# A change to a kernel

A Trainium2 kernel in raw Bass. Each change is traced through the code before it is run; then its result is given, and at the end why.

## The inputs

From the reference program:

~~~python
kernel_name = 'mk_gnn_resnorm_d2_gnn_r8_9ca7ea'
~~~

The reference program's inputs, by name, type and shape:

~~~text
x: float32 [12500, 160]
src: int32 [200000]
dst: int32 [200000]
edge_attr_4: float32 [200000, 4]
node_vec1: float32 [12500, 1]
L0_gnn_wm000: float32 [64, 1, 64]
L0_gnn_wm011: float32 [64, 1, 32]
L0_gnn_wm101: float32 [32, 1, 32]
L0_gnn_wm110: float32 [32, 1, 64]
L0_gnn_lm0: float32 [64, 64]
L0_gnn_lm1: float32 [32, 32]
L0_gnn_wu000: float32 [64, 64, 64]
L0_gnn_wu011: float32 [64, 32, 32]
L0_gnn_wu101: float32 [32, 64, 32]
L0_gnn_wu110: float32 [32, 32, 64]
L0_gnn_lu0: float32 [64, 64]
L0_gnn_lu1: float32 [32, 32]
L1_gnn_Wm_ss: float32 [64, 64]
L1_gnn_Wm_vv: float32 [32, 64]
L1_gnn_Wm_sv: float32 [64, 32]
L1_gnn_Wm_vs: float32 [32, 32]
L1_gnn_Lm_s: float32 [64, 64]
L1_gnn_Lm_v: float32 [32, 32]
L1_gnn_Wu_ss: float32 [64, 64, 64]
L1_gnn_Wu_vv: float32 [32, 32, 64]
L1_gnn_Wu_sv: float32 [64, 32, 32]
L1_gnn_Wu_vs: float32 [32, 64, 32]
L1_gnn_Lu_s: float32 [64, 64]
L1_gnn_Lu_v: float32 [32, 32]
~~~

## The kernel

This version passes the check below. Parts that the changes do not touch are left out, as marked.

~~~python
from contextlib import ExitStack
import concourse.bass as bass
import numpy as np
from concourse import mybir
ALU = mybir.AluOpType
ACT = mybir.ActivationFunctionType
AX_X = mybir.AxisListType.X
F32 = mybir.dt.float32
I32 = mybir.dt.int32
BF16 = mybir.dt.bfloat16
P = 128
S = 64
V = 32
D = S + 3 * V
TILE_NODES = 125
BLOCKS = 17
CAP = BLOCKS * P
REC = 8
COUNT_COLS = 4
COUNT_BUFS = 4
EPS = 1e-5
RAW, DIST, VR, RS = 0, D, 2 * D, 2 * D + V
FEAT = RS + 3 * S
HALF = 2 * D
SS = S * S
KV = 2 * V
MIX = V * KV
VV = V * V
QC = VV // P
ROUND = 1024
R0, R1 = SS // ROUND, MIX // ROUND
RS_ALL = R0 + R1
USES = R0 + 3 * R1
def used(r):
    return r + 1 if r < R0 else R0 + 3 * (r + 1 - R0)
class Named:
    pass
def layer_scales(layer):
    i3 = 1.0 / np.sqrt(3.0)
    if layer == 0:
        m, f0, f1 = 1.0 / np.sqrt(S + V), 1.0 / np.sqrt(S * S + V * V), 1.0 / np.sqrt(2 * S * V)
        return dict(m_ss=m, m_vv=i3 * m, m_sv=m, m_vs=m, l_s=S ** -0.5, l_v=V ** -0.5,
                    u_ss=f0, u_vv=i3 * f0, u_sv=f1, u_vs=f1)
    return dict(m_ss=S ** -0.5, m_vv=i3 * V ** -0.5, m_sv=S ** -0.5, m_vs=V ** -0.5,
                l_s=S ** -0.5, l_v=V ** -0.5, u_ss=1.0 / S, u_vv=i3 / V,
                u_sv=(S * V) ** -0.5, u_vs=(S * V) ** -0.5)
def build(nc, x, src, dst, attr, weights, out, tiles=None):
    N = x.shape[0]
    E = src.shape[0]
    NT = N // TILE_NODES
    assert NT * TILE_NODES == N and NT % 2 == 0
    COLS = -(-E // P)
    LAST = E - (P - 1) * COLS
    GROUP = COUNT_COLS * COUNT_BUFS
    STEPS = -(-COLS // GROUP)
    W = STEPS * GROUP
    SPILL0 = NT * CAP
    SLOTS = SPILL0 + COLS * P
    FILL = next(k for k in range(256, 0, -1) if SLOTS // P % k == 0)
    FILLS = SLOTS // P // FILL
    assert FILLS * FILL * P == SLOTS and 0 < LAST <= COLS and (COUNT_COLS + 1) * NT <= 512
    TRASH = N
    tiles = tiles or NT
    slots = nc.dram_tensor("slots", [SLOTS, REC], F32).ap()
    x_mid = nc.dram_tensor("x_mid", [N, D], F32).ap()
    ZROWS = -(-(N + P) // P) * P
    spill_sums = nc.dram_tensor("spill_sums", [ZROWS, FEAT], F32).ap()
    with ExitStack() as whole:
        def sb(name, shape, dt=F32, ctx=whole):
            return ctx.enter_context(nc.sbuf_tensor(name, shape, dt))
        def sem(name):
            return whole.enter_context(nc.semaphore(name))
        def bank(name, n=1):
            return whole.enter_context(nc.psum_tensor(name, [P, 512 * n], F32))
# ... lines 75 to 78 left out
        VRT = slice(2 * D, 2 * D + TILE_NODES)
        ident = sb("ident", [P, P])
        after = sb("after", [P, P])
        ones_f = sb("ones_f", [P, P])
        node_iota_i = sb("node_iota_i", [P, TILE_NODES], I32)
        node_iota = sb("node_iota", [P, TILE_NODES])
# ... lines 85 to 118 left out
        so.after = sb("after_bf", [P, P], BF16, early)
        so.ones = sb("ones_bf", [P, P], BF16, early)
        so.onehot = sb("bucket_onehot", [P, 2, COUNT_COLS + 1, NT], BF16, early)
        so.pick = sb("pick", [P, 2, COUNT_COLS, NT], F32, early)
        so.before = sb("before", [P, 2, NT], F32, early)
# ... lines 124 to 128 left out
        recs = [sb(f"recs{b}", [P, BLOCKS, REC]) for b in range(2)]
        feat = [sb(f"feat{b}", [P, BLOCKS, FEAT]) for b in range(2)]
        onehot = [sb(f"onehot{b}", [P, BLOCKS, TILE_NODES]) for b in range(2)]
# ... lines 132 to 138 left out
        q3 = sb("q3", [P, 3 * VV])
        ys_t = sb("ys_t", [P, TILE_NODES])
        v_t = sb("v_t", [3 * V, TILE_NODES])
        work = sb("work", [P, 3 * ROUND])
        q = sb("q", [P, V * V])
        q_t = sb("q_t", [P, V * V // P, TILE_NODES])
        upd = sb("upd", [P, D])
# ... lines 146 to 158 left out
        hot, counted, ranking, ranked, packed = sem("hot"), sem("counted"), sem("ranking"), sem("ranked"), sem("packed")
# ... lines 160 to 163 left out
        HM = TILE_NODES
        def layer_sems(layer):
            s = {}
            for n in ("hot", "vr_mul", "vr", "scaled", "edges_done", "z_out", "turned", "turned_out", "agg",
                      "y_out", "y_turned", "y_turned_out", "prods", "prods_used", "upd", "q_mul", "q_add",
                      "q_ready", "q_turned", "q_turned_out", "lin", "lin_out", "h_part", "h_ready", "squares",
                      "deviation", "inverse", "normed",
                      "sp_rec", "sp_x", "sp_link", "sp_diag", "sp_keys", "sp_feat", "sp_sum", "sp_idx",
                      "sp_old", "sp_new", "sp_put", "sp_zero", "sp_zeroed", "sp_done"):
                s[n] = sem(f"{n}_l{layer}")
            for n in ("rec_in", "gathered", "x_in", "stored", "spill_in"):
                s[n] = [sem(f"{n}{b}_l{layer}") for b in range(2)]
            return s
        LS = [layer_sems(layer) for layer in range(2)]
        block = whole.enter_context(nc.Block())
        def sweep(eng, step):
            step(0, 0, 0, True, True, False)
            step(1, 0, 1, True, True, True)
            step(2, 1, 0, True, True, True)
            with eng.Fori(1, tiles // 2 - 1) as i:
                step(2 * i + 1, i, 1, True, True, True)
                step(2 * i + 2, i + 1, 0, True, True, True)
            step(tiles - 1, tiles // 2 - 1, 1, False, True, True)
            step(tiles, tiles // 2, 0, False, False, True)
        def following(half, b):
            return (half, 1) if b == 0 else (half + 1, 0)
        def at_least(t, n):
            return not isinstance(t, int) or t >= n
        @block.sync
        def _(sp):
# ... lines 194 to 218 left out
            for layer in range(2):
# ... lines 220 to 236 left out
                def load_records(t, b, s=s):
                    sp.dma_start(recs[b][:, :, :], slots[bass.ds(t * CAP, CAP), :].rearrange("(p k) c -> p k c", k=BLOCKS)
                                 ).then_inc(s["rec_in"][b], 16)
                def load_spill_sums(t, b, s=s):
                    with sp.If(n_spill > 0):
                        sp.dma_start(spill_in[b][0:HM, :], spill_sums[bass.ds(t * HM, HM), :]).then_inc(s["spill_in"][b], 16)
                def step(t, half, b, prep, edges, nodes, s=s, table=table, to=to):
                    if prep:
                        if at_least(t, 1):
                            sp.wait_ge(s["scaled"], BLOCKS * t)
                            sp.wait_ge(s["vr"], t)
                        load_records(t + 1, 1 - b)
                    if edges:
                        if at_least(t, 1):
                            sp.wait_ge(s["edges_done"], t)
                        if at_least(t, 2):
                            sp.wait_ge(s["h_ready"], t - 1)
                            sp.wait_ge(s["q_mul"], t - 1)
                        sp.dma_start(xt[b][0:HM, :], table[bass.ds(t * HM, HM), :]).then_inc(s["x_in"][b], 16)
                    if prep:
                        load_spill_sums(t + 1, 1 - b)
                    if at_least(t, 2):
                        sp.wait_ge(s["normed"], t - 1)
                        sp.dma_start(to[bass.ds((t - 2) * HM, HM), :], res[b][0:HM, :]).then_inc(s["stored"][b], 16)
# ... lines 261 to 268 left out
        def _(g):
# ... lines 270 to 280 left out
            g.affine_select(after[:, :], ones_f[:, :], [[1, P]], ALU.is_gt, 0.0, base=0, channel_multiplier=-1).then_inc(iotas, 1)
            g.affine_select(ident[:, :], ones_f[:, :], [[1, P]], ALU.is_equal, 0.0, base=0, channel_multiplier=-1).then_inc(iotas, 1)
            last_slot = g.to_reg(SLOTS - 1)
            def carry():
                g.sem_inc(dma_go, 1)
# ... lines 286 to 301 left out
            for layer in range(2):
                s = LS[layer]
                table = x if layer == 0 else x_mid
                if layer == 1:
                    for b in range(2):
                        g.wait_ge(LS[0]["stored"][b], 16 * (tiles // 2))
                with g.If(n_spill > 0):
                    n_zero = -(-(ZROWS // P * FEAT) // (BLOCKS * FEAT))
                    g.wait_ge(s["sp_zeroed"], 16 * n_zero)
                    with g.Fori(0, n_spill) as k:
                        g.wait_ge(s["sp_rec"], 16 * k + 16)
                        carry()
                        g.indirect_dma_start(out=feat[1][:, 0, 0:D], out_offset=None, in_=table[:, :],
                                             in_offset=bass.IndirectOffsetOnAxis(ap=spill_rec[:, 0:1].bitcast(I32), axis=0)
                                             ).then_inc(s["sp_x"], 16)
                        g.wait_ge(s["sp_idx"], k + 1)
                        carry()
                        g.indirect_dma_start(out=spill_rows[:, :], out_offset=None, in_=spill_sums[:, :],
                                             in_offset=bass.IndirectOffsetOnAxis(ap=spill_idx[:, :], axis=0)
                                             ).then_inc(s["sp_old"], 16)
                        g.wait_ge(s["sp_new"], 2 * k + 2)
                        carry()
                        g.indirect_dma_start(out=spill_sums[:, :], out_offset=bass.IndirectOffsetOnAxis(ap=spill_idx[:, :], axis=0),
                                             in_=spill_rows[:, :], in_offset=None).then_inc(s["sp_put"], 16)
                    g.wait_ge(s["sp_put"], 16 * n_spill)
                g.nop().then_inc(s["sp_done"], 1)
                def gather(half, b, free, s=s, table=table):
                    if free is not None:
                        g.wait_ge(s["edges_done"], free)
                    g.wait_ge(s["rec_in"][b], 16 * half + 16)
                    carry()
                    for k in range(BLOCKS):
                        g.indirect_dma_start(out=feat[b][:, k, RAW:RAW + D], out_offset=None, in_=table[:, :],
                                             in_offset=bass.IndirectOffsetOnAxis(ap=recs[b][:, k, 0:1].bitcast(I32), axis=0)
                                             ).then_inc(s["gathered"][b], 16)
                def vector_products(n, nb, nh, s=s):
                    g.wait_ge(s["x_in"][nb], 16 * nh + 16)
                    g.wait_ge(s["y_out"], 4 * n + 4)
                    g.wait_ge(s["q_ready"], n)
                    g.tensor_tensor(q3[0:HM, :].rearrange("p (i u v) -> p i u v", i=3, u=V),
                                    xt[nb][0:HM, S:D].rearrange("p (u i) -> p i u", i=3).unsqueeze(3).broadcast_to([HM, 3, V, V]),
                                    yv[nb][0:HM, :, 0:V].unsqueeze(2).broadcast_to([HM, 3, V, V]), ALU.mult).then_inc(s["q_mul"], 1)
                def step(t, half, b, prep, edges, nodes, s=s):
                    if prep:
                        gather(*following(half, b), t if at_least(t, 1) else None)
                    if nodes:
                        vector_products(t - 1, 1 - b, half if b == 1 else half - 1)
                gather(0, 0, None)
                sweep(g, step)
        @block.vector
        def _(ve):
            ve.memset(so.empty[:, :, :], 0.0).then_inc(empty_made, 1)
            ve.wait_ge(empty_made, 1)
            ve.memset(so.empty[:, :, 1:2], -1.0).then_inc(empty_made, 1)
            for layer in range(2):
                for z in (wt[layer].bil[:, :], wt[layer].lin0[:, :], wt[layer].lin1[:, :]):
                    last = ve.memset(z, 0.0)
            last.then_inc(w_zeroed, 1)
            ve.memset(eps_col[:, :], EPS)
            ve.memset(so.onehot[:, :, :, :], 0.0)
            ve.memset(so.before[:, :, :], 0.0)
            ve.memset(so.spills[:, :, :], 0.0)
            ve.memset(so.ones_row[:, :], 1.0)
            ve.memset(so.rec[:, :, :, :], 0.0).then_inc(consts, 1)
            ve.wait_ge(iotas, 4)
            ve.tensor_copy(so.iota[:, :], so.iota_i[:, :])
            ve.tensor_copy(trash[:, :], trash_i[:, :])
            ve.tensor_copy(node_iota[:, :], node_iota_i[:, :]).then_inc(consts, 1)
            ve.wait_ge(edges_in, 16 * 6)
            n = 0
            def chain(ins):
                nonlocal n
                n += 1
                ins.then_inc(keyed, 1)
                ve.wait_ge(keyed, n)
            bk, lo, tmp = so.bucket[:, :], so.local[:, :], so.tmp[:, :]
            chain(ve.tensor_copy(so.src[:, :], so.src_i[:, :]))
            chain(ve.tensor_scalar(tmp, so.src[:, :], 0.5, 1.0 / TILE_NODES, ALU.add, ALU.mult))
            chain(ve.tensor_scalar(so.bucket_i[:, :], tmp, -0.5, None, ALU.add))
            chain(ve.tensor_copy(bk, so.bucket_i[:, :]))
            chain(ve.scalar_tensor_tensor(lo, bk, -float(TILE_NODES), so.src[:, :], ALU.mult, ALU.add))
            chain(ve.tensor_scalar(tmp, lo, 0.0, None, ALU.is_lt))
            chain(ve.tensor_tensor(bk, bk, tmp, ALU.subtract))
            chain(ve.tensor_scalar(tmp, lo, float(TILE_NODES), None, ALU.is_ge))
            chain(ve.tensor_tensor(bk, bk, tmp, ALU.add))
            chain(ve.scalar_tensor_tensor(lo, bk, -float(TILE_NODES), so.src[:, :], ALU.mult, ALU.add))
            chain(ve.tensor_copy(so.spill_row[:, :], so.spill_row_i[:, :]))
            chain(ve.tensor_scalar(tmp, bk, float(NT), float(1 << 20), ALU.is_ge, ALU.mult))
            chain(ve.scalar_tensor_tensor(so.base[:, :], bk, float(CAP), tmp, ALU.mult, ALU.add))
            ve.nop().then_inc(keys_ready, 1)
            with ve.Fori(0, STEPS) as i:
                for b in range(COUNT_BUFS):
# ... lines 394 to 398 left out
                    ve.tensor_tensor(hots, so.bucket[:, bass.ds(o, COUNT_COLS)].unsqueeze(2).broadcast_to([P, COUNT_COLS, NT]),
                                     so.iota[:, :].unsqueeze(1).broadcast_to([P, COUNT_COLS, NT]), ALU.is_equal).then_inc(hot, 1)
                    ve.wait_ge(counted, c + 1)
                    def link(ins):
                        nonlocal m
                        m += 1
                        ins.then_inc(ranking, 1)
                        ve.wait_ge(ranking, 10 * c + m)
# ... lines 407 to 420 left out
                    ve.wait_ge(scattered[b], 16 * COUNT_COLS * i)
                    ve.tensor_tensor(so.slot[:, b, :], pl[1], pl[3], ALU.add).then_inc(ranked, 1)
            ve.wait_ge(spills_turned, 1)
            ve.tensor_reduce(most[0:1, :], small_ps[0:1, 0:P], AX_X, ALU.max).then_inc(keyed, 1)
            ve.wait_ge(keyed, n + 1)
            ve.tensor_copy(spill_blocks[0:1, :], most[0:1, :]).then_inc(flag_ready, 1)
# ... lines 427 to 439 left out
            for layer in range(2):
                s = LS[layer]
                SPILL_LINKS = 16
                with ve.If(n_spill > 0):
                    if layer == 1:
                        ve.wait_ge(LS[0]["edges_done"], tiles)
                    else:
                        ve.wait_ge(sort_done, 1)
                    ve.memset(feat[0][:, :, :], 0.0).then_inc(s["sp_zero"], 1)
                    with ve.Fori(0, n_spill) as k:
                        m = 0
                        def link(ins, s=s, k=k):
                            nonlocal m
                            m += 1
                            ins.then_inc(s["sp_link"], 1)
                            ve.wait_ge(s["sp_link"], SPILL_LINKS * k + m)
                        f = feat[1][:, 0, :]
                        key, c8 = spill_rec[:, 6:7], [spill_key[:, j:j + 1] for j in range(8)]
                        ve.wait_ge(s["sp_rec"], 16 * k + 16)
                        link(ve.tensor_scalar(c8[0], spill_rec[:, 1:2], 0.0, None, ALU.is_ge))
                        link(ve.tensor_scalar(c8[1], c8[0], 1.0, None, ALU.subtract))
                        link(ve.scalar_tensor_tensor(c8[2], key, c8[0], c8[1], ALU.mult, ALU.add))
                        ve.tensor_scalar(spill_same[:, 0, :], ident[:, :], c8[2], None, ALU.mult).then_inc(s["sp_diag"], 1)
                        ve.wait_ge(s["sp_keys"], k + 1)
                        link(ve.tensor_scalar(spill_same[:, 1, :], small_ps[:, 0:P], c8[2], None, ALU.is_equal))
                        link(ve.tensor_tensor(spill_same[:, 0, :], spill_same[:, 1, :], after[:, :], ALU.mult))
                        link(ve.tensor_reduce(c8[3], spill_same[:, 0, :], AX_X, ALU.add))
                        link(ve.tensor_scalar(c8[4], c8[3], 0.0, None, ALU.is_equal))
                        link(ve.tensor_tensor(c8[4], c8[4], c8[0], ALU.mult))
                        link(ve.tensor_tensor(c8[5], key, trash[:, :], ALU.subtract))
                        link(ve.tensor_tensor(c8[6], c8[5], c8[4], ALU.mult))
                        ve.tensor_tensor(spill_idx[:, :], c8[6], trash[:, :], ALU.add).then_inc(s["sp_idx"], 1)
                        ve.wait_ge(s["sp_x"], 16 * k + 16)
                        vec = f[:, S:D].rearrange("p (u i) -> p u i", i=3)
                        link(ve.tensor_scalar(f[:, DIST:DIST + D], f[:, 0:D], spill_rec[:, 5:6], None, ALU.mult))
                        link(ve.tensor_scalar(f[:, VR:VR + V], vec[:, :, 0], spill_rec[:, 2:3], None, ALU.mult))
                        link(ve.scalar_tensor_tensor(f[:, VR:VR + V], vec[:, :, 1], spill_rec[:, 3:4], f[:, VR:VR + V], ALU.mult, ALU.add))
                        link(ve.scalar_tensor_tensor(f[:, VR:VR + V], vec[:, :, 2], spill_rec[:, 4:5], f[:, VR:VR + V], ALU.mult, ALU.add))
                        for i in range(3):
                            rs = ve.tensor_scalar(f[:, RS + S * i:RS + S * i + S], f[:, 0:S], spill_rec[:, 2 + i:3 + i], None, ALU.mult)
                            if i < 2:
                                link(rs)
                        rs.then_inc(s["sp_feat"], 1)
                        assert m == SPILL_LINKS
                        ve.wait_ge(s["sp_sum"], k + 1)
                        ve.wait_ge(s["sp_old"], 16 * k + 16)
                        ve.tensor_tensor(spill_rows[:, 0:HALF], spill_rows[:, 0:HALF], sum_lo[:, 0:HALF], ALU.add).then_inc(s["sp_new"], 1)
                        ve.tensor_tensor(spill_rows[:, HALF:FEAT], spill_rows[:, HALF:FEAT], sum_hi[:, 0:FEAT - HALF], ALU.add).then_inc(s["sp_new"], 1)
                ve.wait_ge(s["sp_done"], 1)
                def prepare(t, half, b, free, s=s):
                    ve.wait_ge(s["rec_in"][b], 16 * half + 16)
                    if at_least(t, 2):
                        ve.wait_ge(s["edges_done"], t - 1)
                    ve.tensor_tensor(onehot[b][:, :, :], recs[b][:, :, 1:2].broadcast_to([P, BLOCKS, HM]),
                                     node_iota[:, :].unsqueeze(1).broadcast_to([P, BLOCKS, HM]), ALU.is_equal).then_inc(s["hot"], 1)
                    ve.wait_ge(s["gathered"][b], 16 * BLOCKS * half + 16 * BLOCKS)
                    if free is not None:
                        ve.wait_ge(*free)
                    vr = work[:, 0:BLOCKS * 3 * V].rearrange("p (k u i) -> p k u i", u=V, i=3)
                    ve.tensor_tensor(vr, feat[b][:, :, S:D].rearrange("p k (u i) -> p k u i", i=3),
                                     recs[b][:, :, 2:5].unsqueeze(2).broadcast_to([P, BLOCKS, V, 3]), ALU.mult).then_inc(s["vr_mul"], 1)
                    ve.wait_ge(s["vr_mul"], t + 1)
                    ve.tensor_reduce(feat[b][:, :, VR:VR + V], vr, AX_X, ALU.add).then_inc(s["vr"], 1)
                def step(t, half, b, prep, edges, nodes, s=s):
                    if not nodes:
                        prepare(t + 1, *following(half, b), (s["vr"], t + 1))
                        return
                    n, nb, nh = t - 1, 1 - b, (half if b == 1 else half - 1)
                    X = xt[nb][0:HM, :]
                    ve.wait_ge(s["x_in"][nb], 16 * nh + 16)
                    if at_least(n, 1) and at_least(t, 2):
                        ve.wait_ge(s["upd"], RS_ALL * n)
                    else:
                        ve.wait_ge(s["vr"], 2)
                    ve.wait_ge(s["h_part"], 3 * n)
                    ve.wait_ge(s["y_out"], 4 * n + 4)
                    for r in range(R0):
                        ve.wait_ge(s["prods"], RS_ALL * n + r + 1)
                        if r >= 2:
                            ve.wait_ge(s["upd"], RS_ALL * n + r - 1)
                        wk = work[0:HM, ROUND * (r % 2):ROUND * (r % 2) + ROUND].rearrange("p (w u) -> p w u", u=S)
                        ve.tensor_tensor(wk, prods_ps[r % 2][0:HM, :].rearrange("p (w u) -> p w u", u=S),
                                         X[:, 0:S].unsqueeze(1).broadcast_to([HM, ROUND // S, S]), ALU.mult).then_inc(s["prods_used"], 1)
                        ve.wait_ge(s["prods_used"], USES * n + used(r))
                        ve.tensor_reduce(upd[0:HM, ROUND // S * r:ROUND // S * (r + 1)], wk, AX_X, ALU.add).then_inc(s["upd"], 1)
                    if at_least(t, 2):
                        normalise(t - 2, half - 1, b, s)
                    if prep:
                        prepare(t + 1, *following(half, b), (s["upd"], RS_ALL * n + R0))
                    ve.wait_ge(s["q_mul"], n + 1)
                    ve.wait_ge(s["q_turned"], 2 * n)
                    ve.tensor_tensor(q[0:HM, :], q3[0:HM, 0:VV], q3[0:HM, VV:2 * VV], ALU.add).then_inc(s["q_add"], 1)
                    ve.wait_ge(s["q_add"], n + 1)
                    ve.tensor_tensor(q[0:HM, :], q[0:HM, :], q3[0:HM, 2 * VV:3 * VV], ALU.add).then_inc(s["q_ready"], 1)
                    wk = work[0:HM, :].rearrange("p (i w k) -> p i w k", i=3, k=KV)
                    upd1 = upd[0:HM, S:D].rearrange("p (w i) -> p i w", i=3)
                    for r in range(R0, R0 + R1):
                        ve.wait_ge(s["prods"], RS_ALL * n + r + 1)
                        if prep and r == R0:
                            ve.wait_ge(s["vr"], t + 2)
                        else:
                            ve.wait_ge(s["upd"], RS_ALL * n + r)
                        for i in range(3):
                            ve.tensor_tensor(wk[:, i, :, :], prods_ps[r % 2][0:HM, :].rearrange("p (w k) -> p w k", k=KV),
                                             yv[nb][0:HM, i, :].unsqueeze(1).broadcast_to([HM, ROUND // KV, KV]), ALU.mult).then_inc(s["prods_used"], 1)
                        ve.wait_ge(s["prods_used"], USES * n + used(r))
                        w0 = ROUND // KV * (r - R0)
                        ve.tensor_reduce(upd1[:, :, w0:w0 + ROUND // KV], wk, AX_X, ALU.add).then_inc(s["upd"], 1)
                    ve.wait_ge(s["lin_out"], 2 * n + 2)
                    ve.wait_ge(s["normed"], n)
                    ve.scalar_tensor_tensor(h[0:HM, :], X, 2.0, lin[0:HM, :], ALU.mult, ALU.add).then_inc(s["h_part"], 1)
                    ve.wait_ge(s["upd"], RS_ALL * n + RS_ALL)
                    ve.wait_ge(s["h_part"], 3 * n + 1)
                    ve.tensor_tensor(h[0:HM, :], h[0:HM, :], upd[0:HM, :], ALU.add).then_inc(s["h_part"], 1)
                    ve.wait_ge(s["h_part"], 3 * n + 2)
                    ve.tensor_reduce(stats[0:HM, 0:1], h[0:HM, :], AX_X, ALU.add).then_inc(s["h_part"], 1)
                    ve.wait_ge(s["h_part"], 3 * n + 3)
                    ve.tensor_scalar(stats[0:HM, 1:2], stats[0:HM, 0:1], -1.0 / D, None, ALU.mult).then_inc(s["h_ready"], 1)
                def normalise(n, half, b, s):
                    ve.wait_ge(s["deviation"], n + 1)
                    ve.wait_ge(s["stored"][b], 16 * half)
                    ve.reciprocal(stats[0:HM, 4:5], stats[0:HM, 3:4]).then_inc(s["inverse"], 1)
                    ve.wait_ge(s["inverse"], n + 1)
                    ve.tensor_scalar(res[b][0:HM, :], h[0:HM, :], stats[0:HM, 1:2], stats[0:HM, 4:5], ALU.add, ALU.mult
                                     ).then_inc(s["normed"], 1)
                prepare(0, 0, 0, None)
                sweep(ve, step)
                normalise(tiles - 1, tiles // 2 - 1, 1, s)
        @block.tensor
        def _(te):
            te.wait_ge(iotas, 9)
            te.wait_ge(consts, 1)
            with te.Fori(0, STEPS) as i:
                for b in range(COUNT_BUFS):
                    te.wait_ge(hot, COUNT_BUFS * i + b + 1)
                    cnt = (sum_lo, sum_hi)[b % 2][:, 0:(COUNT_COLS + 1) * NT]
                    hots = so.onehot[:, b % 2, :, :].rearrange("p j b -> p (j b)")
                    te.matmul(cnt, so.after[:, :], hots, start=True, stop=False)
                    for c in range(1, COUNT_COLS + 1):
                        mm = te.matmul(cnt[:, c * NT:], so.ones[:, :], hots[:, 0:(COUNT_COLS + 1 - c) * NT],
                                       start=False, stop=(c == COUNT_COLS))
                    mm.then_inc(counted, 1)
            te.wait_ge(ranked, COUNT_BUFS * STEPS)
# ... lines 583 to 586 left out
            for layer in range(2):
                s, w = LS[layer], wt[layer]
                with te.If(n_spill > 0):
                    with te.Fori(0, n_spill) as k:
                        te.wait_ge(s["sp_diag"], k + 1)
                        te.matmul(small_ps[:, 0:P], ones_f[:, :], spill_same[:, 0, :], start=True, stop=True).then_inc(s["sp_keys"], 1)
                        te.wait_ge(s["sp_feat"], k + 1)
                        te.matmul(sum_lo[:, 0:HALF], spill_same[:, 1, :], feat[1][:, 0, 0:HALF], start=True, stop=True)
                        te.matmul(sum_hi[:, 0:FEAT - HALF], spill_same[:, 1, :], feat[1][:, 0, HALF:FEAT],
                                  start=True, stop=True).then_inc(s["sp_sum"], 1)
                te.wait_ge(s["sp_done"], 1)
                def sum_edges(t, half, b, ks, s=s):
                    for k in ks:
                        if k == 0:
                            te.wait_ge(s["hot"], t + 1)
                            te.wait_ge(s["vr"], t + 1)
                        te.wait_ge(s["scaled"], BLOCKS * t + k + 1)
                        lhs = onehot[b][:, k, :]
                        te.matmul(sum_lo[0:HM, 0:HALF], lhs, feat[b][:, k, 0:HALF], start=(k == 0), stop=(k == BLOCKS - 1))
                        mm = te.matmul(sum_hi[0:HM, 0:FEAT - HALF], lhs, feat[b][:, k, HALF:FEAT], start=(k == 0), stop=(k == BLOCKS - 1))
                        if k == 0:
                            with te.If(n_spill > 0):
                                te.wait_ge(s["spill_in"][b], 16 * half + 16)
                                te.matmul(sum_lo[0:HM, 0:HALF], ident[0:HM, 0:HM], spill_in[b][0:HM, 0:HALF], start=False, stop=False)
                                te.matmul(sum_hi[0:HM, 0:FEAT - HALF], ident[0:HM, 0:HM], spill_in[b][0:HM, HALF:FEAT], start=False, stop=False)
                        if k == BLOCKS - 1:
                            mm.then_inc(s["edges_done"], 1)
                def step(t, half, b, prep, edges, nodes, s=s, w=w):
                    def some_edges(k0, k1):
                        if edges:
                            sum_edges(t, half, b, range(k0, k1))
# ... lines 618 to 622 left out
                    idn = ident[0:HM, 0:HM]
                    def turn_q(part):
                        for c in range(QC // 2):
                            mm = te.transpose(turn_ps[:, HM * c:HM * c + HM], q[0:HM, P * (c + part * QC // 2):P * (c + part * QC // 2 + 1)], idn)
                        mm.then_inc(s["q_turned"], 1)
                    def bilinear(r):
                        if r >= 2:
                            te.wait_ge(s["prods_used"], USES * n + used(r - 2))
                        elif at_least(n, 1) and at_least(t, 2):
                            te.wait_ge(s["prods_used"], USES * n - USES + used(r + RS_ALL - 2))
                        for hh in range(2):
                            c = ROUND * r + 512 * hh
                            rows = slice(S, P) if c < SS else slice(0, P)
                            mm = te.matmul(prods_ps[r % 2][0:HM, 512 * hh:512 * hh + 512], ys_t[rows, :], w.bil[rows, c:c + 512],
                                           start=True, stop=True)
                        mm.then_inc(s["prods"], 1)
# ... lines 639 to 643 left out
                    te.transpose(small_ps[0:V, VRT], sums[0:HM, 4 * P:FEAT], idn).then_inc(s["turned"], 1)
                    some_edges(0, 2)
                    te.wait_ge(s["turned_out"], 2 * n + 2)
                    te.matmul(small_ps[0:HM, D:D + S], sums_t[:, 0:HM], w.msg0[:, :], start=True, stop=False)
                    te.matmul(small_ps[0:HM, D:D + S], vr_t[:, :], w.msg_vr[:, :], start=False, stop=True)
                    for i in range(3):
                        mm = te.matmul(small_ps[0:HM, D + S + V * i:D + S + V * i + V], sums_t[:, HM * (i + 1):HM * (i + 2)], w.msg1[:, :],
                                       start=True, stop=True)
                    mm.then_inc(s["agg"], 1)
                    some_edges(2, 3)
                    te.wait_ge(s["y_out"], 4 * n + 4)
                    te.transpose(turn_ps[:, 0:HM], ys[nb][0:HM, :], idn)
                    te.transpose(turn_ps[0:3 * V, HM:2 * HM], yx[nb][0:HM, :], idn).then_inc(s["y_turned"], 1)
                    some_edges(3, 4)
                    te.wait_ge(s["y_turned_out"], 2 * n + 2)
                    bilinear(0)
                    bilinear(1)
                    some_edges(4, 6)
                    bilinear(2)
                    some_edges(6, 8)
                    bilinear(3)
                    some_edges(8, 12)
                    bilinear(4)
                    some_edges(12, 14)
                    te.wait_ge(s["q_ready"], n + 1)
                    turn_q(0)
                    some_edges(14, 16)
                    te.wait_ge(s["q_turned_out"], 2 * n + 1)
                    turn_q(1)
                    some_edges(16, BLOCKS)
                    bilinear(5)
                    te.wait_ge(s["q_turned_out"], 2 * n + 2)
                    te.matmul(small_ps[0:HM, S:D], v_t[:, :], w.lin1[:, :], start=True, stop=True)
                    te.matmul(small_ps[0:HM, 0:S], ys_t[:, :], w.lin0[:, :], start=True, stop=False)
                    for c in range(QC):
                        mm = te.matmul(small_ps[0:HM, 0:S], q_t[:, c, :], w.vv[:, c, :], start=False, stop=(c == QC - 1))
                    mm.then_inc(s["lin"], 1)
                sweep(te, step)
        @block.scalar
        def _(ac):
            ac.wait_ge(keys_ready, 1)
            with ac.Fori(0, STEPS) as i:
                for b in range(COUNT_BUFS):
                    o = (COUNT_BUFS * i + b) * COUNT_COLS
                    cols = bass.ds(o, COUNT_COLS)
                    ac.wait_ge(scattered[b], 16 * COUNT_COLS * i)
                    ac.copy(so.rec[:, b, :, 0:1].bitcast(I32), so.dst_i[:, cols].unsqueeze(2)).then_inc(packed, 1)
                    ac.copy(so.rec[:, b, :, 1:2], so.local[:, cols].unsqueeze(2)).then_inc(packed, 1)
                    ac.copy(so.rec[:, b, :, 2:6], so.attr[:, bass.ds(o * 4, COUNT_COLS * 4)].rearrange("p (j f) -> p j f", f=4)
                            ).then_inc(packed, 1)
                    ac.copy(so.rec[:, b, :, 6:7], so.src[:, cols].unsqueeze(2)).then_inc(packed, 1)
            for layer in range(2):
                s = LS[layer]
                def deviation(n, s=s):
                    ac.wait_ge(s["h_ready"], n + 1)
                    ac.activation(sq[0:HM, :], h[0:HM, :], ACT.Square, bias=stats[0:HM, 1:2], accum_out=stats[0:HM, 2:3]).then_inc(s["squares"], 1)
                    ac.wait_ge(s["squares"], n + 1)
                    ac.activation(stats[0:HM, 3:4], stats[0:HM, 2:3], ACT.Sqrt, bias=eps_col[0:HM, :], scale=1.0 / D).then_inc(s["deviation"], 1)
                def scale_edges(t, half, b, ks, s=s):
                    for k in ks:
                        if k == 0:
                            ac.wait_ge(s["gathered"][b], 16 * BLOCKS * half + 16 * BLOCKS)
                        f = feat[b][:, k, :]
                        ac.activation(f[:, DIST:DIST + D], f[:, RAW:RAW + D], ACT.Copy, scale=recs[b][:, k, 5:6])
                        for i in range(3):
                            last = ac.activation(f[:, RS + S * i:RS + S * i + S], f[:, RAW:RAW + S], ACT.Copy, scale=recs[b][:, k, 2 + i:3 + i])
                        last.then_inc(s["scaled"], 1)
                EARLY = BLOCKS - 3
                def linear_part(n, s=s):
                    ac.wait_ge(s["lin"], n + 1)
                    ac.wait_ge(s["h_part"], 3 * n)
                    ac.copy(lin[0:HM, 0:S], small_ps[0:HM, 0:S]).then_inc(s["lin_out"], 1)
                    ac.copy(lin[0:HM, S:D].rearrange("p (u i) -> p u i", i=3),
                            small_ps[0:HM, S:D].rearrange("p (i u) -> p u i", i=3)).then_inc(s["lin_out"], 1)
                def step(t, half, b, prep, edges, nodes, s=s):
                    def scale_next(k0, k1):
                        if prep:
                            scale_edges(t + 1, *following(half, b), range(k0, k1))
                    if not nodes:
                        scale_edges(t, half, b, range(EARLY, BLOCKS))
                        scale_next(0, EARLY)
                        return
                    n, nb, nh = t - 1, 1 - b, (half if b == 1 else half - 1)
                    ac.wait_ge(s["x_in"][nb], 16 * nh + 16)
                    if at_least(t, 3):
                        ac.wait_ge(s["y_turned"], n - 1)
                        ac.wait_ge(s["prods_used"], USES * (n - 1))
                        ac.wait_ge(s["q_mul"], n - 1)
                    xv = xt[nb][0:HM, S:D].rearrange("p (u i) -> p i u", i=3)
                    ac.copy(ys[nb][0:HM, 0:S], xt[nb][0:HM, 0:S]).then_inc(s["y_out"], 1)
                    ac.copy(yx[nb][0:HM, :].rearrange("p (i u) -> p i u", i=3), xv)
                    ac.copy(yv[nb][0:HM, :, V:KV], xv).then_inc(s["y_out"], 1)
                    ac.wait_ge(s["edges_done"], n + 1)
                    lo = sum_lo[0:HM, 0:HALF].rearrange("p (c f) -> p c f", c=2)
                    groups = sums[0:HM, P:4 * P].rearrange("p (i f) -> p i f", i=3)
                    ac.copy(sums[0:HM, 0:P].rearrange("p (c f) -> p c f", c=2), lo[:, :, 0:S]).then_inc(s["z_out"], 1)
                    ac.copy(groups[:, :, S:P].rearrange("p i (c u) -> p i c u", c=2),
                            lo[:, :, S:D].rearrange("p c (u i) -> p i c u", i=3)).then_inc(s["z_out"], 1)
                    ac.copy(groups[:, :, 0:S], sum_hi[0:HM, V:V + 3 * S].rearrange("p (i f) -> p i f", i=3)).then_inc(s["z_out"], 1)
                    ac.copy(sums[0:HM, 4 * P:FEAT], sum_hi[0:HM, 0:V]).then_inc(s["z_out"], 1)
                    if at_least(t, 2):
                        linear_part(t - 2)
                    ac.wait_ge(s["turned"], n + 1)
                    ac.copy(sums_t[:, :], turn_ps[:, 0:4 * HM]).then_inc(s["turned_out"], 1)
                    ac.copy(vr_t[:, :], small_ps[0:V, VRT]).then_inc(s["turned_out"], 1)
                    ac.wait_ge(s["agg"], n + 1)
                    ac.copy(ys[nb][0:HM, S:2 * S], small_ps[0:HM, D:D + S]).then_inc(s["y_out"], 1)
                    ac.copy(yv[nb][0:HM, :, 0:V], small_ps[0:HM, D + S:2 * D].rearrange("p (i u) -> p i u", i=3)).then_inc(s["y_out"], 1)
                    ac.wait_ge(s["y_turned"], n + 1)
                    ac.copy(ys_t[:, :], turn_ps[:, 0:HM]).then_inc(s["y_turned_out"], 1)
                    ac.copy(v_t[:, :], turn_ps[0:3 * V, HM:2 * HM]).then_inc(s["y_turned_out"], 1)
                    if edges:
                        scale_edges(t, half, b, range(EARLY, BLOCKS))
                    if at_least(t, 2):
                        deviation(t - 2)
                    for part, (k0, k1) in enumerate(((0, 8), (8, 10))):
                        scale_next(k0, k1)
                        ac.wait_ge(s["q_turned"], 2 * n + part + 1)
                        ac.copy(q_t[:, QC // 2 * part:QC // 2 * (part + 1), :], turn_ps[:, 0:QC // 2 * HM].rearrange("p (c n) -> p c n", n=HM)
                                ).then_inc(s["q_turned_out"], 1)
                    scale_next(10, EARLY)
                scale_edges(0, 0, 0, range(0, EARLY))
                sweep(ac, step)
                linear_part(tiles - 1)
                deviation(tiles - 1)
_WEIGHTS = {
    "m_ss": ("L0_gnn_wm000", "L1_gnn_Wm_ss"), "m_vv": ("L0_gnn_wm110", "L1_gnn_Wm_vv"),
    "m_sv": ("L0_gnn_wm011", "L1_gnn_Wm_sv"), "m_vs": ("L0_gnn_wm101", "L1_gnn_Wm_vs"),
    "lm_s": ("L0_gnn_lm0", "L1_gnn_Lm_s"), "lm_v": ("L0_gnn_lm1", "L1_gnn_Lm_v"),
    "lu_s": ("L0_gnn_lu0", "L1_gnn_Lu_s"), "lu_v": ("L0_gnn_lu1", "L1_gnn_Lu_v"),
    "u_ss": ("L0_gnn_wu000", "L1_gnn_Wu_ss"), "u_sv": ("L0_gnn_wu011", "L1_gnn_Wu_sv"),
    "u_vs": ("L0_gnn_wu101", "L1_gnn_Wu_vs"), "u_vv": ("L0_gnn_wu110", "L1_gnn_Wu_vv"),
}
def laid_out(name, a):
    if name in ("u_ss", "u_vs"):
        a = a.transpose(1, 2, 0)
        return np.ascontiguousarray(a.reshape(S, SS) if name == "u_ss" else a)
    if name == "u_sv":
        return np.ascontiguousarray(a.transpose(0, 2, 1))
    if name == "u_vv":
        return np.ascontiguousarray(a.reshape(V * V, S))
    return np.ascontiguousarray(a.reshape(-1, a.shape[-1]))
def kernel(**inputs):
    import concourse.bacc as bacc
    from concourse.bass_utils import run_bass_kernel_spmd
    nc = bacc.Bacc("TRN2", target_bir_lowering=False, num_devices=1)
    arrays = {}
    def given(name, a):
        arrays[name] = a
        return nc.dram_tensor(name, a.shape, mybir.dt.from_np(a.dtype), kind="ExternalInput").ap()
# ... lines 794 to 799 left out
    out = nc.dram_tensor("out", inputs["x"].shape, F32, kind="ExternalOutput").ap()
# ... lines 801 to 804 left out
~~~

## The check

Each version is built for the chip and then run in the instruction-level simulator with its race detector on. The run must end, and the outputs must be finite and agree with the reference within bounds. A version can fail by a data race, a semaphore race, a deadlock, NaN or inf, wrong values, a read of memory that it has not written, or a refusal by the build. The simulator fills memory that was never written with NaN and refuses most reads of bytes that still belong to an earlier tile. The race detector takes semaphore waits and drains, with what follows from them, as order. Queue order serves between TensorE's matmuls and transposes, except in the row-tile case below; on another engine it does not order a compute instruction's write after an earlier compute instruction's read, whatever the distance. It also counts as data races, when nothing orders them, two engines on one PSUM bank and 32-partition quadrant, reads included; two matmuls from different row tiles of one tiling mode into one bank and quadrant; and two Pool instructions in which different Q7 cores both read or both write the same 16 partitions, the cores being counted from each operand's start partition. A wait on an engine's compute instruction covers its earlier compute instructions. Most reads of SBUF or PSUM bytes last written under another tensor's name are refused, padding included.

## Change 1, to the kernel above

~~~diff
--- before.py
+++ after.py
@@ -334,19 +334,37 @@
                         g.indirect_dma_start(out=feat[b][:, k, RAW:RAW + D], out_offset=None, in_=table[:, :],
                                              in_offset=bass.IndirectOffsetOnAxis(ap=recs[b][:, k, 0:1].bitcast(I32), axis=0)
                                              ).then_inc(s["gathered"][b], 16)
-                def vector_products(n, nb, nh, s=s):
+                def vector_products(n, vrs, nb, nh, s=s):
                     g.wait_ge(s["x_in"][nb], 16 * nh + 16)
                     g.wait_ge(s["y_out"], 4 * n + 4)
                     g.wait_ge(s["q_ready"], n)
+                    g.wait_ge(s["vr"], vrs)
                     g.tensor_tensor(q3[0:HM, :].rearrange("p (i u v) -> p i u v", i=3, u=V),
                                     xt[nb][0:HM, S:D].rearrange("p (u i) -> p i u", i=3).unsqueeze(3).broadcast_to([HM, 3, V, V]),
                                     yv[nb][0:HM, :, 0:V].unsqueeze(2).broadcast_to([HM, 3, V, V]), ALU.mult).then_inc(s["q_mul"], 1)
+                    g.wait_ge(s["q_mul"], n + 1)
+                    g.wait_ge(s["q_turned"], 2 * n)
+                    g.tensor_tensor(q[0:HM, :], q3[0:HM, 0:VV], q3[0:HM, VV:2 * VV], ALU.add).then_inc(s["q_add"], 1)
+                    g.wait_ge(s["q_add"], n + 1)
+                    g.tensor_tensor(q[0:HM, :], q[0:HM, :], q3[0:HM, 2 * VV:3 * VV], ALU.add).then_inc(s["q_ready"], 1)
+                def vr_products(t, half, b, after_q, s=s):
+                    g.wait_ge(s["gathered"][b], 16 * BLOCKS * half + 16 * BLOCKS)
+                    if after_q:
+                        g.wait_ge(s["q_ready"], t - 1)
+                    elif t > 0:
+                        g.wait_ge(s["vr"], t)
+                    g.tensor_tensor(q3[:, 0:BLOCKS * 3 * V].rearrange("p (k u i) -> p k u i", u=V, i=3),
+                                    feat[b][:, :, S:D].rearrange("p k (u i) -> p k u i", i=3),
+                                    recs[b][:, :, 2:5].unsqueeze(2).broadcast_to([P, BLOCKS, V, 3]), ALU.mult).then_inc(s["vr_mul"], 1)
                 def step(t, half, b, prep, edges, nodes, s=s):
                     if prep:
                         gather(*following(half, b), t if at_least(t, 1) else None)
                     if nodes:
-                        vector_products(t - 1, 1 - b, half if b == 1 else half - 1)
+                        vector_products(t - 1, t + 1 if edges else t, 1 - b, half if b == 1 else half - 1)
+                    if prep:
+                        vr_products(t + 1, *following(half, b), nodes)
                 gather(0, 0, None)
+                vr_products(0, 0, 0, False)
                 sweep(g, step)
         @block.vector
         def _(ve):
@@ -486,31 +504,26 @@
                         ve.tensor_tensor(spill_rows[:, 0:HALF], spill_rows[:, 0:HALF], sum_lo[:, 0:HALF], ALU.add).then_inc(s["sp_new"], 1)
                         ve.tensor_tensor(spill_rows[:, HALF:FEAT], spill_rows[:, HALF:FEAT], sum_hi[:, 0:FEAT - HALF], ALU.add).then_inc(s["sp_new"], 1)
                 ve.wait_ge(s["sp_done"], 1)
-                def prepare(t, half, b, free, s=s):
+                def one_hot(t, half, b, s=s):
                     ve.wait_ge(s["rec_in"][b], 16 * half + 16)
                     if at_least(t, 2):
                         ve.wait_ge(s["edges_done"], t - 1)
                     ve.tensor_tensor(onehot[b][:, :, :], recs[b][:, :, 1:2].broadcast_to([P, BLOCKS, HM]),
                                      node_iota[:, :].unsqueeze(1).broadcast_to([P, BLOCKS, HM]), ALU.is_equal).then_inc(s["hot"], 1)
-                    ve.wait_ge(s["gathered"][b], 16 * BLOCKS * half + 16 * BLOCKS)
-                    if free is not None:
-                        ve.wait_ge(*free)
-                    vr = work[:, 0:BLOCKS * 3 * V].rearrange("p (k u i) -> p k u i", u=V, i=3)
-                    ve.tensor_tensor(vr, feat[b][:, :, S:D].rearrange("p k (u i) -> p k u i", i=3),
-                                     recs[b][:, :, 2:5].unsqueeze(2).broadcast_to([P, BLOCKS, V, 3]), ALU.mult).then_inc(s["vr_mul"], 1)
+                def sum_vr(t, b, s=s):
                     ve.wait_ge(s["vr_mul"], t + 1)
-                    ve.tensor_reduce(feat[b][:, :, VR:VR + V], vr, AX_X, ALU.add).then_inc(s["vr"], 1)
+                    ve.tensor_reduce(feat[b][:, :, VR:VR + V], q3[:, 0:BLOCKS * 3 * V].rearrange("p (k u i) -> p k u i", u=V, i=3),
+                                     AX_X, ALU.add).then_inc(s["vr"], 1)
                 def step(t, half, b, prep, edges, nodes, s=s):
+                    if prep:
+                        one_hot(t + 1, *following(half, b))
                     if not nodes:
-                        prepare(t + 1, *following(half, b), (s["vr"], t + 1))
+                        sum_vr(t + 1, 1 - b)
                         return
                     n, nb, nh = t - 1, 1 - b, (half if b == 1 else half - 1)
                     X = xt[nb][0:HM, :]
                     ve.wait_ge(s["x_in"][nb], 16 * nh + 16)
-                    if at_least(n, 1) and at_least(t, 2):
-                        ve.wait_ge(s["upd"], RS_ALL * n)
-                    else:
-                        ve.wait_ge(s["vr"], 2)
+                    ve.wait_ge(s["upd"], RS_ALL * n)
                     ve.wait_ge(s["h_part"], 3 * n)
                     ve.wait_ge(s["y_out"], 4 * n + 4)
                     for r in range(R0):
@@ -525,20 +538,12 @@
                     if at_least(t, 2):
                         normalise(t - 2, half - 1, b, s)
                     if prep:
-                        prepare(t + 1, *following(half, b), (s["upd"], RS_ALL * n + R0))
-                    ve.wait_ge(s["q_mul"], n + 1)
-                    ve.wait_ge(s["q_turned"], 2 * n)
-                    ve.tensor_tensor(q[0:HM, :], q3[0:HM, 0:VV], q3[0:HM, VV:2 * VV], ALU.add).then_inc(s["q_add"], 1)
-                    ve.wait_ge(s["q_add"], n + 1)
-                    ve.tensor_tensor(q[0:HM, :], q[0:HM, :], q3[0:HM, 2 * VV:3 * VV], ALU.add).then_inc(s["q_ready"], 1)
+                        sum_vr(t + 1, 1 - b)
                     wk = work[0:HM, :].rearrange("p (i w k) -> p i w k", i=3, k=KV)
                     upd1 = upd[0:HM, S:D].rearrange("p (w i) -> p i w", i=3)
                     for r in range(R0, R0 + R1):
                         ve.wait_ge(s["prods"], RS_ALL * n + r + 1)
-                        if prep and r == R0:
-                            ve.wait_ge(s["vr"], t + 2)
-                        else:
-                            ve.wait_ge(s["upd"], RS_ALL * n + r)
+                        ve.wait_ge(s["upd"], RS_ALL * n + r)
                         for i in range(3):
                             ve.tensor_tensor(wk[:, i, :, :], prods_ps[r % 2][0:HM, :].rearrange("p (w k) -> p w k", k=KV),
                                              yv[nb][0:HM, i, :].unsqueeze(1).broadcast_to([HM, ROUND // KV, KV]), ALU.mult).then_inc(s["prods_used"], 1)
@@ -562,7 +567,8 @@
                     ve.wait_ge(s["inverse"], n + 1)
                     ve.tensor_scalar(res[b][0:HM, :], h[0:HM, :], stats[0:HM, 1:2], stats[0:HM, 4:5], ALU.add, ALU.mult
                                      ).then_inc(s["normed"], 1)
-                prepare(0, 0, 0, None)
+                one_hot(0, 0, 0)
+                sum_vr(0, 0)
                 sweep(ve, step)
                 normalise(tiles - 1, tiles // 2 - 1, 1, s)
         @block.tensor
@@ -658,19 +664,19 @@
                     te.wait_ge(s["y_turned_out"], 2 * n + 2)
                     bilinear(0)
                     bilinear(1)
-                    some_edges(4, 6)
+                    some_edges(4, 5)
                     bilinear(2)
-                    some_edges(6, 8)
+                    some_edges(5, 7)
                     bilinear(3)
-                    some_edges(8, 12)
+                    some_edges(7, 9)
                     bilinear(4)
-                    some_edges(12, 14)
+                    some_edges(9, 12)
                     te.wait_ge(s["q_ready"], n + 1)
                     turn_q(0)
-                    some_edges(14, 16)
+                    some_edges(12, 14)
                     te.wait_ge(s["q_turned_out"], 2 * n + 1)
                     turn_q(1)
-                    some_edges(16, BLOCKS)
+                    some_edges(14, BLOCKS)
                     bilinear(5)
                     te.wait_ge(s["q_turned_out"], 2 * n + 2)
                     te.matmul(small_ps[0:HM, S:D], v_t[:, :], w.lin1[:, :], start=True, stop=True)
@@ -756,12 +762,11 @@
                         scale_edges(t, half, b, range(EARLY, BLOCKS))
                     if at_least(t, 2):
                         deviation(t - 2)
-                    for part, (k0, k1) in enumerate(((0, 8), (8, 10))):
+                    for part, (k0, k1) in enumerate(((0, EARLY), (EARLY, EARLY))):
                         scale_next(k0, k1)
                         ac.wait_ge(s["q_turned"], 2 * n + part + 1)
                         ac.copy(q_t[:, QC // 2 * part:QC // 2 * (part + 1), :], turn_ps[:, 0:QC // 2 * HM].rearrange("p (c n) -> p c n", n=HM)
                                 ).then_inc(s["q_turned_out"], 1)
-                    scale_next(10, EARLY)
                 scale_edges(0, 0, 0, range(0, EARLY))
                 sweep(ac, step)
                 linear_part(tiles - 1)
~~~

### Trace

1. The diff, in order.
 - Pool: `vector_products` gains `vrs`, a wait on `vr`, and both adds into `q` (`q_add`, `q_ready`). New `vr_products` writes `q3[:, 0:1632]` from `feat`/`recs` and increments `vr_mul`. Pool `step` and prologue call them.
 - Vector: `prepare` splits into `one_hot` (start of step) and `sum_vr` (reads `q3`, writes `feat` VR, increments `vr`). The `work` waits change, and the adds into `q` go.
 - Tensor: edge blocks are spread differently between `bilinear` and `turn_q`.
 - Scalar: `scale_next` ranges become (0,14) and (14,14); the trailing call goes.

2. Shapes. S=64, V=32, D=160, VV=1024, so `q3` is [128, 3072] fp32. The vr product needs 17·3·32 = 1632 columns, which fits. All 128 partitions of those columns are written by `vr_products` before `sum_vr` reads them, so partitions 125..127 are not read unwritten. Operands are SBUF fp32 with partition plus three dims, the same rank as the `i u v` product already on Pool. No Pool operand is in PSUM. All Pool operands start at partition 0, so each Q7 core keeps its own 16 partitions.

3. First trips on Pool. `gather(0,0,None)`, then `vr_products(0,0,0,False)`: waits `gathered[0]` ≥ 272, and t=0 needs no further wait. `vr_mul`=1. Vector: `one_hot(0)`, `sum_vr(0,0)` waits `vr_mul` ≥ 1, `vr`=1. Step 0: Pool gathers tile 1 into buffer 1, then `vr_products(1,0,1,False)` waits `vr` ≥ 1, so the reduce of tile 0 has finished reading `q3`. Vector: `one_hot(1,0,1)`, `sum_vr(1,1)` waits `vr_mul` ≥ 2, `vr`=2. The comparison `t > 0` sees only Python integers, since `after_q` is True in every register step.

4. Does the node product overwrite vr products still being read? Step 1: `vector_products(0, 2, 0, 0)` waits `vr` ≥ 2, so tile 1's reduce is complete. It writes `q3`, waits `q_mul` ≥ 1, adds, waits `q_add` ≥ 1, adds, `q_ready`=1. `vr_products(2,1,0,True)` waits `q_ready` ≥ 1, after both adds read `q3`. Middle step t=7: needs `vr` ≥ 8, then `q_ready`=7, and `vr_products(8)` waits `q_ready` ≥ 7. Step tiles-1: `vrs`=tiles. Step tiles has edges False and again waits `vr` ≥ tiles, the final count. Every handover of `q3` is through completion semaphores, including the same-engine ones. The Trainium skill, on the GPSIMD engine, says consecutive Pool instructions are no barrier between cores; here each handover has its wait anyway.

5. `q` itself. The first add for tile n waits `q_turned` ≥ 2n, so both transposes of tile n-1 have read it; Pool's own earlier read is covered by `q_ready` ≥ n. Tensor waits `q_ready` ≥ n+1 before `turn_q(0)`. The increments number one per tile, as before, now from Pool only. No different increment can meet a wait.

6. Buffers that the split on Vector might leave unprotected. `sum_vr(t+1)` writes VR of `feat[1-b]`, last read by edges of t-1; `one_hot(t+1)` earlier on Vector waits `edges_done` ≥ t. That closes WAR for both `onehot` and VR. The dropped `gathered` wait concerned columns S:D, now read by Pool, which has that wait. VR is columns 320..351, gather writes 0..159. SP reloads `recs` after `scaled` ≥ 17t and `vr` ≥ t: `vr` follows `vr_mul` (Pool's read) and the earlier `one_hot` on Vector. The next gather waits `edges_done`, whose matmuls waited `vr`, hence Pool's read of `feat`.

7. `work`. It no longer holds vr products. Step 1, n=0: `upd` ≥ 0, nothing earlier pending in layer 0. For n>0, `upd` ≥ 6n covers all reduces. r=2 waits 6n+1, r=3 waits 6n+2, r=4 waits 6n+4 before writing all three parts, r=5 waits 6n+5. Replacing `vr` ≥ t+2 at r=4 is right because the four reduces, not `sum_vr`, are the readers. In layer 1 n=0, the last layer-0 reduce was already covered by Vector's `upd` ≥ 6n+6 wait.

8. Layer change. Can Pool's layer-1 `vr_products(0)` hit layer-0 readers of `q3`? Pool had waited `vr` ≥ tiles, and layer 1 begins with `stored` waits; these follow `normed`, `lin_out`, `lin`, the last `turn_q` and `q_ready`. The same chain protects `q`.

9. First-use time. `q3` is written earlier than before, possibly over bytes of the sorting stage. The allocation and some sort/end waits are left out (partly left out: kernel, lines 124-163, 194-218, 286-301, 427-439). Printed lines show that Pool has passed `If(n_spill > 0)` and waits `gathered`, behind `rec_in`, whose slots hold the scattered output. `feat[0]` is gathered at the same point under the same protection.

10. Deadlock check, step t. Vector opens with `rec_in` for t+1 and `edges_done` ≥ t. The latter came before `bilinear(5)` of tensor step t-1, which Vector already consumed. SP's load for t+1 follows `scaled` ≥ 17t, `vr` ≥ t and its prior `normed` ≥ t-2, all from earlier steps. Pool needs `y_out` from Scalar step t, which needs `agg`, not `sum_vr(t+1)`. Vector's four R0 rounds need `bilinear(0..3)`, interleaved with tile-t edges k<9, needing `vr` ≥ t+1 from the step before. Then `sum_vr(t+1)` waits `vr_mul` ≥ t+2, which Pool gives after `q_ready`, itself needing only `q_turned` ≥ 2n. No cycle.

11. Scalar now scales 14 blocks of t+1 before copying the first `q` transposes. This needs `gathered` of t+1, issued at the head of Pool step t after `edges_done` ≥ t. Blocks 14..16 of t are scaled before that, so tensor's edges are never starved. `range(14,14)` is empty; blocks 0..13 are done once each.

12. Tensor ranges: 0-2, 2-3, 3-4, 4-5, 5-7, 7-9, 9-12, 12-14, 14-17. All 17 blocks once, in order; start at k=0, stop and `edges_done` at k=16. The edge sums go to `sum_lo`/`sum_hi`, apart from `prods_ps` and `turn_ps`, whose waits stay put, so no new bank pairing arises. The `z_out` wait falls in lines 639-643 (left out) and precedes unchanged `some_edges(0, 2)`.

13. Weighing. Values are the same products and sums, with the same fp32 add order. The riskiest access is Pool's node product over `q3` while Vector may be reducing vr products; `g.wait_ge(s["vr"], vrs)` closes it, and `q_ready` ≥ t-1 closes the reverse. The remaining doubt is the unseen allocation overlap. The forecast is a pass.

Verdict before the run: it passes the check (chance of passing: 90 in 100).

### Result

The version passed the check.

## Why change 1 passed

A near version was refused by the build:

~~~text
AssertionError: tensor_tensor on nc.gpsimd: is_equal with in0 dt.float32, in1 dt.float32 and out dt.float32 has no Pool-engine datapath: with a floating-point out the Pool engine runs only pow, or add, subtract and mult on floating-point inputs (neuron-cc: NCC_IBIR766 "the Pool engine only supports pow/add/subtract/mult for float TensorTensor", or NCC_IXCG966 / NCC_IXCG083 when in0 is a 32- or 64-bit integer); use nc.vector.tensor_tensor
  line 801, in kernel: build(nc, x, src, dst, attr, weights, out)
  line 268, in build: @block.gpsimd
  line 355, in _: one_hot(0)
  line 345, in one_hot: g.tensor_tensor(onehot[b][:, :, :], recs[b][:, :, 1:2].broadcast_to([P, BLOCKS, HM]),
~~~

From that version to this one (the hunks that bear on the fault; one other is left out):

~~~diff
--- before.py
+++ after.py
@@ -335,23 +335,35 @@
                                              in_offset=bass.IndirectOffsetOnAxis(ap=recs[b][:, k, 0:1].bitcast(I32), axis=0)
                                              ).then_inc(s["gathered"][b], 16)
-                def vector_products(n, nb, nh, s=s):
+                def vector_products(n, vrs, nb, nh, s=s):
                     g.wait_ge(s["x_in"][nb], 16 * nh + 16)
                     g.wait_ge(s["y_out"], 4 * n + 4)
                     g.wait_ge(s["q_ready"], n)
+                    g.wait_ge(s["vr"], vrs)
                     g.tensor_tensor(q3[0:HM, :].rearrange("p (i u v) -> p i u v", i=3, u=V),
                                     xt[nb][0:HM, S:D].rearrange("p (u i) -> p i u", i=3).unsqueeze(3).broadcast_to([HM, 3, V, V]),
                                     yv[nb][0:HM, :, 0:V].unsqueeze(2).broadcast_to([HM, 3, V, V]), ALU.mult).then_inc(s["q_mul"], 1)
-                def one_hot(b, s=s):
-                    g.tensor_tensor(onehot[b][:, :, :], recs[b][:, :, 1:2].broadcast_to([P, BLOCKS, HM]),
-                                    node_iota[:, :].unsqueeze(1).broadcast_to([P, BLOCKS, HM]), ALU.is_equal).then_inc(s["hot"], 1)
+                    g.wait_ge(s["q_mul"], n + 1)
+                    g.wait_ge(s["q_turned"], 2 * n)
+                    g.tensor_tensor(q[0:HM, :], q3[0:HM, 0:VV], q3[0:HM, VV:2 * VV], ALU.add).then_inc(s["q_add"], 1)
+                    g.wait_ge(s["q_add"], n + 1)
+                    g.tensor_tensor(q[0:HM, :], q[0:HM, :], q3[0:HM, 2 * VV:3 * VV], ALU.add).then_inc(s["q_ready"], 1)
+                def vr_products(t, half, b, after_q, s=s):
+                    g.wait_ge(s["gathered"][b], 16 * BLOCKS * half + 16 * BLOCKS)
+                    if after_q:
+                        g.wait_ge(s["q_ready"], t - 1)
+                    elif t > 0:
+                        g.wait_ge(s["vr"], t)
+                    g.tensor_tensor(q3[:, 0:BLOCKS * 3 * V].rearrange("p (k u i) -> p k u i", u=V, i=3),
+                                    feat[b][:, :, S:D].rearrange("p k (u i) -> p k u i", i=3),
+                                    recs[b][:, :, 2:5].unsqueeze(2).broadcast_to([P, BLOCKS, V, 3]), ALU.mult).then_inc(s["vr_mul"], 1)
                 def step(t, half, b, prep, edges, nodes, s=s):
                     if prep:
                         gather(*following(half, b), t if at_least(t, 1) else None)
                     if nodes:
-                        vector_products(t - 1, 1 - b, half if b == 1 else half - 1)
+                        vector_products(t - 1, t + 1 if edges else t, 1 - b, half if b == 1 else half - 1)
                     if prep:
-                        one_hot(1 - b)
+                        vr_products(t + 1, *following(half, b), nodes)
                 gather(0, 0, None)
-                one_hot(0)
+                vr_products(0, 0, 0, False)
                 sweep(g, step)
         @block.vector
@@ -493,24 +505,24 @@
                         ve.tensor_tensor(spill_rows[:, HALF:FEAT], spill_rows[:, HALF:FEAT], sum_hi[:, 0:FEAT - HALF], ALU.add).then_inc(s["sp_new"], 1)
                 ve.wait_ge(s["sp_done"], 1)
-                def prepare(t, half, b, free, s=s):
-                    ve.wait_ge(s["gathered"][b], 16 * BLOCKS * half + 16 * BLOCKS)
-                    if free is not None:
-                        ve.wait_ge(*free)
-                    vr = work[:, 0:BLOCKS * 3 * V].rearrange("p (k u i) -> p k u i", u=V, i=3)
-                    ve.tensor_tensor(vr, feat[b][:, :, S:D].rearrange("p k (u i) -> p k u i", i=3),
-                                     recs[b][:, :, 2:5].unsqueeze(2).broadcast_to([P, BLOCKS, V, 3]), ALU.mult).then_inc(s["vr_mul"], 1)
+                def one_hot(t, half, b, s=s):
+                    ve.wait_ge(s["rec_in"][b], 16 * half + 16)
+                    if at_least(t, 2):
+                        ve.wait_ge(s["edges_done"], t - 1)
+                    ve.tensor_tensor(onehot[b][:, :, :], recs[b][:, :, 1:2].broadcast_to([P, BLOCKS, HM]),
+                                     node_iota[:, :].unsqueeze(1).broadcast_to([P, BLOCKS, HM]), ALU.is_equal).then_inc(s["hot"], 1)
+                def sum_vr(t, b, s=s):
                     ve.wait_ge(s["vr_mul"], t + 1)
-                    ve.tensor_reduce(feat[b][:, :, VR:VR + V], vr, AX_X, ALU.add).then_inc(s["vr"], 1)
+                    ve.tensor_reduce(feat[b][:, :, VR:VR + V], q3[:, 0:BLOCKS * 3 * V].rearrange("p (k u i) -> p k u i", u=V, i=3),
+                                     AX_X, ALU.add).then_inc(s["vr"], 1)
                 def step(t, half, b, prep, edges, nodes, s=s):
+                    if prep:
+                        one_hot(t + 1, *following(half, b))
                     if not nodes:
-                        prepare(t + 1, *following(half, b), (s["vr"], t + 1))
+                        sum_vr(t + 1, 1 - b)
                         return
                     n, nb, nh = t - 1, 1 - b, (half if b == 1 else half - 1)
                     X = xt[nb][0:HM, :]
                     ve.wait_ge(s["x_in"][nb], 16 * nh + 16)
-                    if at_least(n, 1) and at_least(t, 2):
-                        ve.wait_ge(s["upd"], RS_ALL * n)
-                    else:
-                        ve.wait_ge(s["vr"], 2)
+                    ve.wait_ge(s["upd"], RS_ALL * n)
                     ve.wait_ge(s["h_part"], 3 * n)
                     ve.wait_ge(s["y_out"], 4 * n + 4)
@@ -564,5 +568,6 @@
                     ve.tensor_scalar(res[b][0:HM, :], h[0:HM, :], stats[0:HM, 1:2], stats[0:HM, 4:5], ALU.add, ALU.mult
                                      ).then_inc(s["normed"], 1)
-                prepare(0, 0, 0, None)
+                one_hot(0, 0, 0)
+                sum_vr(0, 0)
                 sweep(ve, step)
                 normalise(tiles - 1, tiles // 2 - 1, 1, s)
~~~

The change moves elementwise work to Pool, and it could most easily have broken on which ALU operations Pool accepts. The near version put `one_hot` on Pool with `ALU.is_equal` and fp32 output. The build refused it: in a `tensor_tensor` with a floating-point out, Pool runs only pow, or add, subtract and mult on floating-point inputs. That rule comes from the message, not from a skill page.

Here `ve.tensor_tensor(onehot[b][:, :, :], ... ALU.is_equal)` stays on Vector. Pool receives only `ALU.mult` in `vr_products` and `ALU.add` for `q`, on SBUF fp32 operands.

The second risk is `q3`, now shared by the vr products and the node products.
- `g.wait_ge(s["vr"], vrs)` holds the node product until Vector's reduce has read the vr products.
- `g.wait_ge(s["q_ready"], t - 1)` holds the next vr product until both adds are done.
- `ve.wait_ge(s["vr_mul"], t + 1)` orders the reduce after Pool's write.

In `work`, `ve.wait_ge(s["upd"], RS_ALL * n + r)` now orders round 4 after the four earlier reduces. What removing any of these waits would do was not run.

On a chip. No chip run of this version is shown, and a pass in the simulator leaves that open.

The trace in hindsight. The forecast was right. Steps 3, 4 and 7 decide it: they close `q3` and `work`.

Step 10 has three slips, none changing the result.
- "interleaved with tile-t edges k<9": `bilinear(3)` follows `some_edges(5, 7)`, so k<7.
- "itself needing only `q_turned` ≥ 2n": `q_ready` also needs `x_in`, `y_out` 4n+4, the previous `q_ready` and `vr`.
- "which Vector already consumed": false at t=1, because Vector's step 0 returns before any `prods` wait; Tensor's tile-0 edges give `edges_done` 1.

Step 2 checked shape and memory but not whether Pool runs the operation, which is the near version's fault. Step 9 rested on left-out lines, and step 12 in part. The pass settles the allocation doubt for the simulator only.

To carry over. When elementwise work moves to Pool, check each ALU operation with its dtypes against what Pool accepts, then check that a scratch buffer shared by two products has a completion wait in both directions.
